# A change to a kernel

A Trainium2 kernel in Tile for eight cores. Each change is traced through the code before it is run; then its result is given, and at the end why.

## The inputs

From the reference program:

~~~python
kernel_name = 'mk_seq_preln_d1_jaxref_r4_da95c1'
_drawn_inputs = setup_float32
def setup_float32(seed: int=0):
    np.random.seed(seed)
    _w = jnp.asarray
    def _L0_attn_setup():
        import jax, jax.numpy as jnp
        import numpy as np
        B, S, D = (4, 512, 256)
        key = jax.random.key(0)
        k1, k2, k3, k4 = jax.random.split(key, 4)
        x = jax.random.normal(k1, (B, S, D), dtype=jnp.float32)
        Qw = jax.random.normal(k2, (D, D), dtype=jnp.float32) / 40
        Kw = jax.random.normal(k3, (D, D), dtype=jnp.float32) / 40
        Vw = jax.random.normal(k4, (D, D), dtype=jnp.float32) / 40
        return {'x': x, 'Qw': Qw, 'Kw': Kw, 'Vw': Vw}
    _L0_attn_in = _L0_attn_setup()
    def _L0_ffn_setup():
        import jax, jax.numpy as jnp
        import numpy as np
        D_IN, D_H, D_OUT = (256, 256, 256)
        D_MOE = 1024
        N_EXPERTS = 8
        TOP_K = 2
        key = jax.random.key(0)
        ks = jax.random.split(key, 10)
        s = lambda d: 1.0 / np.sqrt(d)
        x = jax.random.normal(ks[0], (2, 512, D_IN), dtype=jnp.float32)
        W_in = jax.random.normal(ks[1], (D_IN, D_H), dtype=jnp.float32) * s(D_IN)
        b_in = jnp.zeros((D_H,), jnp.float32)
        W_gate = jax.random.normal(ks[2], (D_H, N_EXPERTS), dtype=jnp.float32) * s(D_H)
        b_gate = jnp.zeros((N_EXPERTS,), jnp.float32)
        W1 = jax.random.normal(ks[3], (N_EXPERTS, D_H, D_MOE), dtype=jnp.float32) * s(D_H)
        b1 = jnp.zeros((N_EXPERTS, D_MOE), jnp.float32)
        W2 = jax.random.normal(ks[4], (N_EXPERTS, D_MOE, D_H), dtype=jnp.float32) * s(D_MOE)
        b2 = jnp.zeros((N_EXPERTS, D_H), jnp.float32)
        W_out = jax.random.normal(ks[5], (D_H, D_OUT), dtype=jnp.float32) * s(D_H)
        b_out = jnp.zeros((D_OUT,), jnp.float32)
        return {'x': x, 'W_in': W_in, 'b_in': b_in, 'W_gate': W_gate, 'b_gate': b_gate, 'W1': W1, 'b1': b1, 'W2': W2, 'b2': b2, 'W_out': W_out, 'b_out': b_out}
    _L0_ffn_in = _L0_ffn_setup()
    _d = {'L0_attn_x': _L0_attn_in['x'], 'L0_attn_Qw': _L0_attn_in['Qw'], 'L0_attn_Kw': _L0_attn_in['Kw'], 'L0_attn_Vw': _L0_attn_in['Vw'], 'L0_ffn_W_in': _L0_ffn_in['W_in'], 'L0_ffn_b_in': _L0_ffn_in['b_in'], 'L0_ffn_W_gate': _L0_ffn_in['W_gate'], 'L0_ffn_b_gate': _L0_ffn_in['b_gate'], 'L0_ffn_W1': _L0_ffn_in['W1'], 'L0_ffn_b1': _L0_ffn_in['b1'], 'L0_ffn_W2': _L0_ffn_in['W2'], 'L0_ffn_b2': _L0_ffn_in['b2'], 'L0_ffn_W_out': _L0_ffn_in['W_out'], 'L0_ffn_b_out': _L0_ffn_in['b_out']}
    _x0 = _d['L0_attn_x']
    _d['L0_attn_x'] = jax.random.normal(jax.random.fold_in(jax.random.key(0), 1), (1, 4096, 256), dtype=_x0.dtype)
    del _x0
    return _d
def setup_float32(seed=0):
    import zlib
    import numpy as np
    out = dict(_drawn_inputs(seed))
    spreads = {'L0_ffn_b_in': (0.0, 0.1),
     'L0_ffn_b_gate': (0.0, 0.1),
     'L0_ffn_b1': (0.0, 0.1),
     'L0_ffn_b2': (0.0, 0.1),
     'L0_ffn_b_out': (0.0, 0.1)}
    factors = {}
    for name, (base, spread) in spreads.items():
        noise = np.random.default_rng([zlib.crc32(name.encode()), seed]).standard_normal(out[name].shape)
        drawn = base * np.exp(spread * noise) if base else spread * noise
        out[name] = jnp.asarray(drawn.astype(out[name].dtype))
    for name, factor in factors.items():
        out[name] = (out[name] * factor).astype(out[name].dtype)
    return out
def setup_inputs():
    return {k: jnp.asarray(v).astype(jnp.bfloat16) for k, v in setup_float32(0).items()}
~~~

## The kernel

This version passes the check below. Parts that the changes do not touch are left out, as marked.

~~~python
import ml_dtypes
import numpy as np
from concourse import bass, mybir
BF = mybir.dt.bfloat16
F32 = mybir.dt.float32
ACT = mybir.ActivationFunctionType
ALU = mybir.AluOpType
AX = mybir.AxisListType
ENG = mybir.EngineType
D = 256
# ... lines 11 to 16 stand in the diff
    for g in gens:
        for _ in g:
            pass
def merge(main, side, lead=0, per=1):
    n = 0
    done = False
    for _ in main:
        n += 1
        if n > lead and not done:
            for _ in range(per):
                if next(side, "end") == "end":
                    done = True
                    break
    for _ in side:
        pass
def kernel(tc, ins, outs):
    nc = tc.nc
    out = outs[0]
    x2d = ins["L0_attn_x"][0]
    k = np.arange(128)[None, :, None]
# ... lines 37 to 42 stand in the diff
        tc.tile_pool(name="const", bufs=1) as cpool,
# ... lines 44 to 49 stand in the diff
        def bank(dt=F32):
            n = 512 if dt == F32 else 1024
            return psp.tile([128, n], dt, tag="bank", name="bank")
        mask = cpool.tile([128, 16], BF, name="mask")
        xo = cpool.tile([128, 4, D], BF, name="xo")
        wq = cpool.tile([128, 2, D], BF, name="wq")
        wk = cpool.tile([128, 2, D], BF, name="wk")
        winT = cpool.tile([128, 2, D], BF, name="winT")
        wv = cpool.tile([128, 2, D], BF, name="wv")
        win = cpool.tile([128, 2, D], BF, name="win")
        wout = cpool.tile([128, 2, D], BF, name="wout")
        wg = cpool.tile([128, 2, NE], BF, name="wg")
        b1r = cpool.tile([64, 128], BF, name="b1r")
        b2 = cpool.tile([NE, D], BF, name="b2")
        bin_c = cpool.tile([128, 2], BF, name="bin_c")
        bin_b = cpool.tile([128, D], BF, name="bin_b")
        bout_b = cpool.tile([128, D], BF, name="bout_b")
        bg_b = cpool.tile([128, NE], BF, name="bg_b")
        xa = [big.tile([128, 4, D + 8], BF, name=f"xa{g}") for g in range(8)]
        xT = [big.tile([128, 2, 512], BF, name=f"xT{g}") for g in range(8)]
        w1 = [big.tile([128, 2, 1024], BF, name=f"w1_{e}") for e in range(NE)]
        w2 = [big.tile([128, 8, D], BF, name=f"w2_{e}") for e in range(NE)]
        def two(ap):
            return ap.rearrange("(c p) n -> p c n", p=128)
        def load_xa(eng, g):
            eng.dma_start(out=xa[g][:, :, 0:D], in_=x2d[512 * g : 512 * (g + 1), :].rearrange("(j p) d -> p j d", p=128))
        def load_xT(g):
            nc.sync.dma_start_transpose(out=xT[g][:], in_=x2d[512 * g : 512 * (g + 1), :])
        nc.scalar.dma_start(out=wk[:], in_=two(ins["L0_attn_Kw"][:, :]))
        nc.scalar.dma_start(out=wq[:], in_=two(ins["L0_attn_Qw"][:, :]))
        nc.sync.dma_start(
            out=xo[:],
            in_=x2d.rearrange("(t p r) d -> p t r d", p=128, r=8)[:, :, bass.ds(pid, 1), :].rearrange("p t r d -> p t (r d)"),
# ... lines 83 to 91 left out
        ident = cpool.tile([128, 128], BF, name="ident")
        identf = cpool.tile([128, 128], F32, name="identf")
        upp = cpool.tile([128, 128], BF, name="upp")
        onesb = cpool.tile([128, 128], BF, name="onesb")
        meanb = cpool.tile([128, 128], BF, name="meanb")
        meanf = cpool.tile([128, 128], F32, name="meanf")
        iot = cpool.tile([128, CAP], BF, name="iot")
        epsc = cpool.tile([128, 1], F32, name="epsc")
        nc.vector.memset(epsc[:], EPS)
        nc.vector.memset(onesb[:], 1.0)
        nc.vector.memset(meanb[:], 1.0 / D)
# ... lines 103 to 108 stand in the diff
            if i:
                nc.gpsimd.memset(t[:, 0 : 16 * i], 0.0)
            pbuf.append(t)
        for g in range(4, 8):
# ... lines 113 to 119 stand in the diff
        nc.sync.dma_start(out=wg[:], in_=two(ins["L0_ffn_W_gate"][:, :]))
        for g in range(4, 8):
            load_xT(g)
        nc.sync.dma_start(out=bin_c[:], in_=ins["L0_ffn_b_in"][:].rearrange("(c p) -> p c", p=128))
        nc.sync.dma_start(out=bin_b[:], in_=ins["L0_ffn_b_in"][:].unsqueeze(0).broadcast_to([128, D]))
        nc.sync.dma_start(out=bg_b[:], in_=ins["L0_ffn_b_gate"][:].unsqueeze(0).broadcast_to([128, NE]))
        nc.sync.dma_start(out=b1r[:], in_=ins["L0_ffn_b1"][:, :].rearrange("e (m p) -> (e m) p", p=128))
        nc.sync.dma_start(out=b2[:], in_=ins["L0_ffn_b2"][:, :])
        for e in range(NE):
            nc.sync.dma_start(out=w1[e][:], in_=two(ins["L0_ffn_W1"][e]))
            nc.sync.dma_start(out=w2[e][:], in_=two(ins["L0_ffn_W2"][e]))
            if e == 2:
                nc.sync.dma_start(out=bout_b[:], in_=ins["L0_ffn_b_out"][:].unsqueeze(0).broadcast_to([128, D]))
                nc.sync.dma_start(out=wout[:], in_=two(ins["L0_ffn_W_out"][:, :]))
        def var256(st, n, pool, tagp):
            dd = pool.tile([128, n], F32, name=tagp + "dd")
            vv = pool.tile([128, n], F32, name=tagp + "vv")
            nc.vector.tensor_tensor(out=dd[:], in0=st[:, :, 1], in1=st[:, :, 4], op=ALU.subtract)
            nc.vector.tensor_tensor(out=vv[:], in0=st[:, :, 2], in1=st[:, :, 5], op=ALU.add)
            nc.vector.tensor_tensor(out=dd[:], in0=dd[:], in1=dd[:], op=ALU.mult)
            nc.vector.scalar_tensor_tensor(out=vv[:], in0=dd[:], scalar=64.0, in1=vv[:], op0=ALU.mult, op1=ALU.add)
# ... lines 141 to 146 stand in the diff
            wkm = cpool.tile([128, 2], F32, name="wkm")
            kp = bank(BF)
            qp = bank(BF)
            for src, ps in ((wk, kp), (wq, qp)):
                for c in range(2):
                    for m in range(2):
                        nc.tensor.transpose(ps[:, m * D + c * 128 : m * D + (c + 1) * 128], src[:, c, m * 128 : (m + 1) * 128], ident[:])
            nc.vector.tensor_reduce(out=wkm[:], in_=kp[:, 0:512].rearrange("p (c n) -> p c n", c=2), axis=AX.X, op=ALU.add)
            nc.scalar.copy(out=wqT[:].rearrange("p c n -> p (c n)"), in_=qp[:, 0:512])
            nc.vector.tensor_scalar(out=wkm[:], in0=wkm[:], scalar1=1.0 / D, scalar2=None, op0=ALU.mult)
            for c in range(2):
                nc.vector.tensor_scalar(out=wkTc[:, c, :], in0=kp[:, c * D : (c + 1) * D], scalar1=wkm[:, c : c + 1], scalar2=1.0 / 16.0, op0=ALU.subtract, op1=ALU.mult)
            aps = bank()
# ... lines 160 to 162 left out
            nc.scalar.copy(out=A[:].rearrange("p c n -> p (c n)"), in_=aps[:])
        def own(h):
            st = work.tile([128, 2, 6], F32, name="sto")
            for i in range(2):
                nc.vector.bn_stats(out=st[:, i, :], in_=xo[:, 2 * h + i, :])
            yield
            vv = var256(st, 2, work, "o")
            me = work.tile([128, 2], F32, name="meo")
            rs = work.tile([128, 2], F32, name="rso")
            nmr = work.tile([128, 2], F32, name="nmr")
            nc.scalar.activation(out=rs[:], in_=vv[:], func=ACT.Ln, bias=epsc[:], scale=1.0 / D)
            nc.vector.tensor_tensor(out=me[:], in0=st[:, :, 1], in1=st[:, :, 4], op=ALU.add)
            nc.scalar.activation(out=rs[:], in_=rs[:], func=ACT.Exp, scale=-0.5)
            yield
            nc.vector.tensor_scalar(out=me[:], in0=me[:], scalar1=0.5, scalar2=None, op0=ALU.mult)
            nc.vector.scalar_tensor_tensor(out=nmr[:], in0=me[:], scalar=-1.0, in1=rs[:], op0=ALU.mult, op1=ALU.mult)
            xn = work.tile([128, 2, D], BF, name="xno")
            nc.vector.tensor_scalar(out=xn[:, 0, :], in0=xo[:, 2 * h, :], scalar1=me[:, 0:1], scalar2=rs[:, 0:1], op0=ALU.subtract, op1=ALU.mult)
            nc.scalar.activation(out=xn[:, 1, :], in_=xo[:, 2 * h + 1, :], func=ACT.Identity, scale=rs[:, 1:2], bias=nmr[:, 1:2])
            xnT = work.tile([128, 2, 256], BF, name="xnoT")
            tps = bank(BF)
            for i in range(2):
                for c in range(2):
                    nc.tensor.transpose(tps[:, c * 256 + i * 128 : c * 256 + (i + 1) * 128], xn[:, i, c * 128 : (c + 1) * 128], ident[:])
            yield
            nc.vector.tensor_copy(out=xnT[:].rearrange("p c n -> p (c n)"), in_=tps[:, 0:512])
            qps = bank()
            for m in range(2):
                for c in range(2):
                    nc.tensor.matmul(qps[:, m * 256 : (m + 1) * 256], lhsT=A[:, c, m * 128 : (m + 1) * 128], rhs=xnT[:, c, :], start=(c == 0), stop=(c == 1))
            yield
            nc.scalar.copy(out=qT[h][:].rearrange("p c n -> p (c n)"), in_=qps[:])
            yield
        opsum = {}
        rs_g = [None] * 8
        lr_g = [None] * 8
        def stats(g):
            st = work.tile([128, 4, 6], F32, name="st")
            for j in range(4):
                nc.vector.bn_stats(out=st[:, j, :], in_=xa[g][:, j, 0:D])
                if j == 1:
                    yield
            yield
            vv = var256(st, 4, work, "s")
            ln = work.tile([128, 4], F32, name="ln")
            rs = cpool.tile([128, 4], F32, name=f"rs{g}")
            lr = cpool.tile([128, 4], F32, name=f"lr{g}")
            rs_g[g] = rs
            lr_g[g] = lr
            nc.scalar.activation(out=ln[:], in_=vv[:], func=ACT.Ln, bias=epsc[:], scale=1.0 / D)
            nc.vector.tensor_scalar(out=lr[:], in0=ln[:], scalar1=-0.5, scalar2=None, op0=ALU.mult)
            nc.scalar.activation(out=rs[:], in_=ln[:], func=ACT.Exp, scale=-0.5)
            nc.scalar.activation(out=xa[g][:, :, D : D + 1], in_=ln[:].unsqueeze(2), func=ACT.Exp, scale=0.5)
            yield
        def attention(h, lag=2):
            nkb = 16 * (h + 1)
            q = []
            def pv(kb, p, off0):
                g, j = divmod(kb, 4)
                for i in range(2):
                    t = 2 * h + i
                    if kb >= 8 * (t + 1):
                        continue
                    if kb == 0:
                        opsum[t] = bank()
                    off = off0[i]
                    nc.tensor.matmul(
                        opsum[t][:, 0 : D + 1],
                        lhsT=p[:, off : off + 128],
                        rhs=xa[g][:, j, 0 : D + 1],
                        start=(kb == 0),
                        stop=(kb == 8 * t + 7),
                    )
            for kb in range(nkb):
                g, j = divmod(kb, 4)
                rk = kb - 16 * h
                sp = bank()
                if rk < 0:
                    lo, n = 0, 256
                    p = work4.tile([128, 256], BF, name="pfull")
                    rel = 0
                    off0 = (0, 128)
                else:
                    lo, n = 16 * rk, 256 - 16 * rk
                    p = pbuf[rk % 8]
                    base = 128 * (rk // 8)
                    rel = lo - base
                    off0 = (0 - base, 128 - base)
                for c in range(2):
                    nc.tensor.matmul(sp[:, 0:n], lhsT=xT[g][:, c, j * 128 : (j + 1) * 128], rhs=qT[h][:, c, lo:256], start=(c == 0), stop=(c == 1))
                nc.scalar.activation(out=p[:, rel : rel + n], in_=sp[:, 0:n], func=ACT.Exp, scale=rs_g[g][:, j : j + 1], bias=lr_g[g][:, j : j + 1])
                if rk >= 0:
                    nc.gpsimd.tensor_tensor(out=p[:, rel : rel + 16], in0=p[:, rel : rel + 16], in1=mask[:], op=ALU.mult)
                q.append((kb, p, off0))
                if len(q) > lag:
                    pv(*q.pop(0))
                yield
            while q:
                pv(*q.pop(0))
                yield
# ... lines 263 to 266 left out
        b1T = cpool.tile([128, 64], F32, name="b1T")
        def prep_weights():
            for src, dst in ((wv, wvc), (win, winc)):
                ps = bank()
                for c in range(2):
                    nc.tensor.matmul(ps[:, 0:D], lhsT=meanb[:], rhs=src[:, c, :], start=(c == 0), stop=(c == 1))
                for c in range(2):
                    nc.vector.tensor_tensor(out=dst[:, c, :], in0=src[:, c, :], in1=ps[:, 0:D], op=ALU.subtract)
                yield
            wgf = cpool.tile([128, 2, NE], F32, name="wgf")
            ps = bank()
            for m in range(2):
                for c in range(2):
                    nc.tensor.matmul(ps[:, m * NE : (m + 1) * NE], lhsT=winT[:, c, m * 128 : (m + 1) * 128], rhs=wg[:, c, :], start=(c == 0), stop=(c == 1))
            nc.vector.tensor_copy(out=wgf[:].rearrange("p c n -> p (c n)"), in_=ps[:, 0 : 2 * NE])
            yield
            ps = bank()
            for c in range(2):
                nc.tensor.matmul(ps[:, 0:NE], lhsT=meanf[:], rhs=wgf[:, c, :], start=(c == 0), stop=(c == 1))
            for c in range(2):
                nc.vector.tensor_tensor(out=wgc[:, c, :], in0=wgf[:, c, :], in1=ps[:, 0:NE], op=ALU.subtract)
            yield
            binr = cpool.tile([128, 2, 128], BF, name="binr")
            for c in range(2):
                nc.gpsimd.tensor_copy(out=binr[:, c, :], in_=bin_c[:, c : c + 1].broadcast_to([128, 128]))
            ps = bank()
            for c in range(2):
                nc.tensor.matmul(ps[:, 0:NE], lhsT=binr[:, c, :], rhs=wg[:, c, :], start=(c == 0), stop=(c == 1))
            nc.vector.tensor_tensor(out=gb[:], in0=ps[:, 0:NE], in1=bg_b[:], op=ALU.add)
            yield
            ps = bank(BF)
            nc.tensor.transpose(ps[:, 0:64], b1r[:], ident[0:64, 0:64])
            nc.vector.tensor_copy(out=b1T[:], in_=ps[:, 0:64])
            yield
# ... lines 301 to 306 stand in the diff
            st = work.tile([128, 2, 6], F32, name="st2")
# ... lines 308 to 313 stand in the diff
                nc.scalar.copy(out=ob[:], in_=opsum[t][:, 0:D])
                nc.vector.reciprocal(out=rden[:, i : i + 1], in_=opsum[t][:, D : D + 1])
                tp = bank(BF)
                for c in range(2):
                    nc.tensor.transpose(tp[:, c * 128 : (c + 1) * 128], ob[:, c * 128 : (c + 1) * 128], ident[:])
                tps.append(tp)
            yield
            yps = []
            for i in range(2):
                oT = work4.tile([128, 2, 128], BF, name="oT")
                nc.vector.tensor_copy(out=oT[:].rearrange("p c n -> p (c n)"), in_=tps[i][:, 0:256])
                yp = bank()
                for c in range(2):
                    nc.tensor.matmul(yp[:, 0:D], lhsT=oT[:, c, :], rhs=wvc[:, c, :], start=(c == 0), stop=(c == 1))
                yps.append(yp)
            yield
            xps = []
            for i in range(2):
                t = 2 * h + i
                nc.vector.scalar_tensor_tensor(out=x2[:, t, :], in0=yps[i][:, 0:D], scalar=rden[:, i : i + 1], in1=xo[:, t, :], op0=ALU.mult, op1=ALU.add)
                xp = bank()
                for c in range(2):
                    nc.tensor.transpose(xp[:, c * 128 : (c + 1) * 128], x2[:, t, c * 128 : (c + 1) * 128], identf[:])
                xps.append(xp)
            yield
            for i in range(2):
                t = 2 * h + i
                nc.vector.bn_stats(out=st[:, i, :], in_=x2[:, t, :])
                nc.scalar.copy(out=x2Tf[:, i].rearrange("p c n -> p (c n)"), in_=xps[i][:, 0:256])
            vv = var256(st, 2, work, "p")
            rs = work.tile([128, 2], F32, name="rs2")
            nc.scalar.activation(out=rs[:], in_=vv[:], func=ACT.Ln, bias=epsc[:], scale=1.0 / D)
            nc.scalar.activation(out=rs[:], in_=rs[:], func=ACT.Exp, scale=-0.5)
            yield
            lp = bank()
            for i in range(2):
                for c in range(2):
                    nc.tensor.matmul(lp[:, i * NE : (i + 1) * NE], lhsT=x2Tf[:, i, c, :], rhs=wgc[:, c, :], start=(c == 0), stop=(c == 1))
            nc.gpsimd.tensor_copy(out=x2Tb[:], in_=x2Tf[:])
            for i in range(2):
                nc.vector.scalar_tensor_tensor(out=lg[:, i, :], in0=lp[:, i * NE : (i + 1) * NE], scalar=rs[:, i : i + 1], in1=gb[:], op0=ALU.mult, op1=ALU.add)
            yield
            m8 = work.tile([128, 2, NE], F32, name="m8")
            ex = work.tile([128, 2, NE], F32, name="ex")
            sel = work.tile([128, 2, NE], BF, name="sel")
            for i in range(2):
                nc.vector.max(out=m8[:, i, :], in_=lg[:, i, :])
            for i in range(2):
                nc.vector.tensor_scalar(out=sel[:, i, :], in0=lg[:, i, :], scalar1=m8[:, i, 1:2], scalar2=None, op0=ALU.is_ge)
            for i in range(2):
                nc.vector.tensor_scalar(out=ex[:, i, :], in0=lg[:, i, :], scalar1=m8[:, i, 0:1], scalar2=None, op0=ALU.subtract)
            nc.scalar.activation(out=ex[:], in_=ex[:], func=ACT.Exp)
            pp = bank()
# ... lines 367 to 377 stand in the diff
                nc.gpsimd.tensor_copy(out=PK[:, i, 0:512].rearrange("p (e s) -> p e s", e=NE), in_=P[:, i, :, 0:64])
                nc.gpsimd.tensor_copy(out=PK[:, i, 512:768].rearrange("p (e s) -> p e s", e=NE), in_=P[:, i, :, 64:96])
                tp = bank()
                for c in range(2):
                    nc.tensor.matmul(tp[:, 0:D], lhsT=x2Tb[:, i, c, :], rhs=winc[:, c, :], start=(c == 0), stop=(c == 1))
                nc.vector.scalar_tensor_tensor(out=tt[:, 2 * h + i, :], in0=tp[:, 0:D], scalar=rs[:, i : i + 1], in1=bin_b[:], op0=ALU.mult, op1=ALU.add)
                yield
            tg = work.tile([128, 2, NE * CAP], BF, name="tg")
            nn = 4 * CAP
            for g in range(2):
                for c in range(2):
                    ps = bank()
                    for i in range(2):
                        nc.tensor.matmul(
                            ps[:, 0:nn],
                            lhsT=tt[:, 2 * h + i, c * 128 : (c + 1) * 128],
                            rhs=P[:, i, 4 * g : 4 * g + 4, :].rearrange("p e s -> p (e s)"),
                            start=(i == 0),
                            stop=(i == 1),
                        )
                    if c == 0:
                        nc.vector.tensor_copy(out=tg[:, c, g * nn : (g + 1) * nn], in_=ps[:, 0:nn])
                    else:
                        nc.scalar.copy(out=tg[:, c, g * nn : (g + 1) * nn], in_=ps[:, 0:nn])
                yield
            routed[h] = [tg]
            nc.vector.tensor_tensor(out=ex[:], in0=ex[:], in1=sel[:], op=ALU.mult)
# ... lines 405 to 411 stand in the diff
            for i in range(2):
                ps = bank(BF)
                for kk in range(6):
                    nc.tensor.transpose(ps[:, kk * 128 : (kk + 1) * 128], PK[:, i, kk * 128 : (kk + 1) * 128], ident[:])
                if i == 0:
                    nc.vector.tensor_copy(out=G[:, :, i, :], in_=ps[:, 0:768].rearrange("p (e s) -> p e s", e=6))
                else:
                    nc.scalar.copy(out=G[:, :, i, :], in_=ps[:, 0:768].rearrange("p (e s) -> p e s", e=6))
                yield
            gp = bank(BF)
            for i in range(2):
                nc.tensor.transpose(gp[0:NE, i * 128 : (i + 1) * 128], gate[:, i, :], ident[:])
            gT = work.tile([NE, 256], BF, name="gT")
            nc.vector.tensor_copy(out=gT[:], in_=gp[0:NE, 0:256])
            sp = bank()
            for kk in range(6):
                for i in range(2):
                    nc.tensor.matmul(sp[:, kk * NE : (kk + 1) * NE], lhsT=PK[:, i, kk * 128 : (kk + 1) * 128], rhs=gate[:, i, :], start=(i == 0), stop=(i == 1))
            gs = work.tile([128, 6], F32, name="gs")
            for kk in range(6):
                w = 64 if kk < 4 else 32
                e0 = 2 * kk if kk < 4 else 4 * (kk - 4)
                for j in range(128 // w):
                    nc.vector.tensor_copy(out=gs[j * w : (j + 1) * w, kk : kk + 1], in_=sp[j * w : (j + 1) * w, kk * NE + e0 + j : kk * NE + e0 + j + 1])
                if kk == 3:
# ... lines 437 to 443 stand in the diff
            mo = []
            hts = {}
            def s1(e):
                hT = work4.tile([128, 8, CAP], BF, name=f"hT{e % 2}")
                hts[e] = hT
                for half in range(2):
                    hp = bank()
                    for mm in range(4):
                        m = half * 4 + mm
                        for c in range(2):
                            nc.tensor.matmul(
                                hp[:, mm * CAP : (mm + 1) * CAP],
                                lhsT=w1[e][:, c, m * 128 : (m + 1) * 128],
                                rhs=tg[:, c, e * CAP : (e + 1) * CAP],
# ... lines 458 to 460 left out
                    for mm in range(4):
                        m = half * 4 + mm
                        bcol = b1T[:, e * 8 + m : e * 8 + m + 1]
                        if half == 0:
                            nc.scalar.activation(out=hT[:, m, :], in_=hp[:, mm * CAP : (mm + 1) * CAP], func=ACT.Relu, bias=bcol)
                        else:
                            nc.vector.tensor_scalar(out=hT[:, m, :], in0=hp[:, mm * CAP : (mm + 1) * CAP], scalar1=bcol, scalar2=0.0, op0=ALU.add, op1=ALU.max)
            def start_mo():
                gT = routed[h][2]
                mo.append(bank())
                for c in range(2):
                    nc.tensor.matmul(mo[0][:, c * 256 : (c + 1) * 256], lhsT=b2[:, c * 128 : (c + 1) * 128], rhs=gT[:], start=(c == 0), stop=False, skip_group_check=True)
            def evac(kk, ep):
                gs = routed[h][1]
                eb = work4.tile([128, D], BF, name="eb")
# ... lines 476 to 491 left out
            def s2main(pr):
                ep = bank()
# ... lines 494 to 498 left out
            def s2rem(qd):
                ep = bank()
# ... lines 501 to 542 left out
            mT = work.tile([128, 2, 256], BF, name="mT")
            nc.vector.tensor_copy(out=mT[:, 0, :], in_=mo[0][:, 0:256])
            nc.scalar.copy(out=mT[:, 1, :], in_=mo[0][:, 256:512])
            for i in range(2):
                t = 2 * h + i
                nc.gpsimd.tensor_tensor(out=x2[:, t, :], in0=x2[:, t, :], in1=bout_b[:], op=ALU.add)
            yield
            for i in range(2):
                t = 2 * h + i
                yp = bank()
                for c in range(2):
                    nc.tensor.matmul(yp[:, 0:D], lhsT=mT[:, c, i * 128 : (i + 1) * 128], rhs=wout[:, c, :], start=(c == 0), stop=(c == 1))
# ... lines 555 to 560 stand in the diff
                    every[h][:].rearrange("p r i d -> p r (i d)"),
                    mine[h][:].rearrange("p i d -> p (i d)"),
                    remote_sem=recv,
                    repeat="R p f -> S p R f",
                )
                cc.wait_inc(recv, inc, acquire=[every[h][:]])
            for i in range(2):
                t = 2 * h + i
                nc.sync.dma_start(
                    out=out[0, 1024 * t : 1024 * (t + 1), :].rearrange("(p r) d -> p r d", r=8),
                    in_=every[h][:, :, i, :],
                )
        def chained(*gs):
            for g in gs:
                yield from g
        make_A()
        o0 = own(0)
        s0 = stats(0)
        next(o0)
        next(s0)
        next(o0)
        next(s0)
# ... lines 583 to 596 stand in the diff
~~~

## The check

Each version is built for the chip and then run in the instruction-level simulator with its race detector on. The run must end, and the outputs must be finite and agree with the reference within bounds. A version can fail by a data race, a semaphore race, a deadlock, NaN or inf, wrong values, a read of memory that it has not written, or a refusal by the build. The simulator fills memory that was never written with NaN and refuses most reads of bytes that still belong to an earlier tile. Tile gives a tile its slot at its first write; tiles of one tag take their slots in the order in which the code first writes them, while other ready work may be reordered; a deadlock over slots is found when the kernel is built.

## Change 1, to the kernel above

~~~diff
--- before.py
+++ after.py
@@ -11,6 +11,8 @@
 NE = 8
 CAP = 96
 EPS = 1e-5
+LIMIT = 96
+SAFE = 60.0
 def input_shard_spec():
     return {}
 def run(*gens):
@@ -37,6 +39,8 @@
     q = np.arange(16)[None, None, :]
     r = np.arange(8)[:, None, None]
     mk_d = nc.inline_tensor((k <= 8 * q + r).astype(ml_dtypes.bfloat16), name="const_mask")
+    qi = 8 * np.arange(512).reshape(4, 128).T[None] + np.arange(8)[:, None, None]
+    qi_d = nc.inline_tensor(qi.astype(np.float32), name="const_qidx")
     nc.scalar.preload_act_table_set("natural_log_exp_and_others")
     pid = nc.sync.partition_id()
     with (
@@ -44,6 +48,7 @@
         tc.tile_pool(name="big", bufs=1) as big,
         tc.tile_pool(name="work", bufs=2) as work,
         tc.tile_pool(name="work4", bufs=4) as work4,
+        tc.tile_pool(name="slowp", bufs=1) as slowp,
         tc.tile_pool(name="ps", bufs=8, space=bass.MemoryType.PSUM) as psp,
         tc.manual_schedule(engines={ENG.PE, ENG.Activation, ENG.DVE, ENG.Pool, ENG.SP}),
     ):
@@ -103,6 +108,8 @@
         nc.vector.memset(meanf[:], 1.0 / D)
         nc.gpsimd.affine_select(out=ident[:], in_=onesb[:], pattern=[[-1, 128]], compare_op=ALU.is_equal, fill=0.0, base=0, channel_multiplier=1)
         nc.gpsimd.dma_start(out=mask[:], in_=mk_d[bass.ds(nc.gpsimd.partition_id(), 1), :, :].rearrange("r k q -> (r k) q"))
+        qidx = cpool.tile([128, 4], F32, name="qidx")
+        nc.gpsimd.dma_start(out=qidx[:], in_=qi_d[bass.ds(nc.gpsimd.partition_id(), 1), :, :].rearrange("r p t -> (r p) t"))
         pbuf = []
         for i in range(8):
             t = big.tile([128, 256], BF, name=f"pb{i}")
@@ -113,7 +120,13 @@
             load_xa(nc.gpsimd, g)
         nc.gpsimd.affine_select(out=upp[:], in_=onesb[:], pattern=[[1, 128]], compare_op=ALU.is_gt, fill=0.0, base=0, channel_multiplier=-1)
         nc.gpsimd.iota(iot[:], pattern=[[1, CAP]], base=1, channel_multiplier=0, allow_small_or_imprecise_dtypes=True)
+        if LIMIT < CAP:
+            nc.gpsimd.memset(iot[:, LIMIT:], 999.0)
         nc.gpsimd.tensor_copy(out=identf[:], in_=ident[:])
+        iow = cpool.tile([128, 32], F32, name="iow")
+        nc.gpsimd.iota(iow[:], pattern=[[1, 32]], base=1, channel_multiplier=0, allow_small_or_imprecise_dtypes=True)
+        thr = cpool.tile([128, 6], F32, name="thr")
+        nc.gpsimd.iota(thr[:], pattern=[[32, 6]], base=LIMIT, channel_multiplier=0, allow_small_or_imprecise_dtypes=True)
         nc.sync.dma_start(out=wv[:], in_=two(ins["L0_attn_Vw"][:, :]))
         nc.sync.dma_start_transpose(out=winT[:], in_=ins["L0_ffn_W_in"][:, :])
         nc.sync.dma_start(out=win[:], in_=two(ins["L0_ffn_W_in"][:, :]))
@@ -141,6 +154,94 @@
             return vv
         A = cpool.tile([128, 2, D], BF, name="A")
         qT = [cpool.tile([128, 2, 256], BF, name=f"qT{h}") for h in range(2)]
+        qmax = cpool.tile([128, 2], F32, name="qmax")
+        bad = cpool.tile([128, 1], mybir.dt.int32, name="bad")
+        oslow = cpool.tile([128, 4, D + 1], F32, name="oslow")
+        def bound(h):
+            sq = work.tile([128, 2, 256], BF, name="sq")
+            nc.gpsimd.tensor_tensor(out=sq[:], in0=qT[h][:], in1=qT[h][:], op=ALU.mult)
+            yield
+            yield
+            ps = bank()
+            for c in range(2):
+                nc.tensor.matmul(ps[:, 0:256], lhsT=onesb[:], rhs=sq[:, c, :], start=(c == 0), stop=(c == 1))
+            nc.vector.tensor_reduce(out=qmax[:, h : h + 1], in_=ps[:, 0:256], axis=AX.X, op=ALU.max)
+            yield
+        def flag_bad():
+            qm = work.tile([128, 1], F32, name="qm")
+            nc.vector.tensor_reduce(out=qm[:], in_=qmax[:], axis=AX.X, op=ALU.max)
+            nc.vector.tensor_scalar(out=bad[:], in0=qm[:], scalar1=(SAFE / 16.0) ** 2, scalar2=0.0, op0=ALU.is_le, op1=ALU.is_equal)
+            yield
+            yield
+        def slow_attention():
+            sa = slowp.tile([128, 2048], F32, tag="sa", name="sa")
+            sb = slowp.tile([128, 4096], BF, tag="sb", name="sb")
+            kio = sa[:, 0:512]
+            s = sa[:, 512:1024]
+            xk = sb[:, 0:1024].rearrange("p (j d) -> p j d", j=4)
+            xn = sb[:, 1024:2052].rearrange("p (j d) -> p j d", j=4)
+            xnT = sb[:, 2064:3088].rearrange("p (c n) -> p c n", c=2)
+            pe = sb[:, 0:512]
+            tp = bank(BF)
+            sp = bank()
+            op = bank()
+            pT = sb[:, 512:1024]
+            qg = slowp.tile([128, 4], F32, name="qg")
+            mrun = slowp.tile([128, 4], F32, name="mrun")
+            nc.gpsimd.iota(kio, pattern=[[1, 512]], base=0, channel_multiplier=0, allow_small_or_imprecise_dtypes=True)
+            nc.vector.tensor_copy(out=qg[:], in_=qidx[:])
+            nc.vector.memset(mrun[:], -1e30)
+            nc.vector.memset(oslow[:], 0.0)
+            with tc.For_i(0, 4096, 512) as k0:
+                nc.sync.dma_start(out=xk, in_=x2d[bass.ds(k0, 512), :].rearrange("(j p) d -> p j d", p=128))
+                st = slowp.tile([128, 4, 6], F32, name="sts")
+                for j in range(4):
+                    nc.vector.bn_stats(out=st[:, j, :], in_=xk[:, j, :])
+                vv = var256(st, 4, slowp, "sl")
+                rs = slowp.tile([128, 4], F32, name="rss")
+                me = slowp.tile([128, 4], F32, name="mes")
+                nc.scalar.activation(out=rs[:], in_=vv[:], func=ACT.Ln, bias=epsc[:], scale=1.0 / D)
+                nc.scalar.activation(out=rs[:], in_=rs[:], func=ACT.Exp, scale=-0.5)
+                nc.vector.tensor_tensor(out=me[:], in0=st[:, :, 1], in1=st[:, :, 4], op=ALU.add)
+                nc.vector.tensor_scalar(out=me[:], in0=me[:], scalar1=0.5, scalar2=None, op0=ALU.mult)
+                nc.vector.memset(xn[:, :, D : D + 1], 1.0)
+                for j in range(4):
+                    nc.vector.tensor_scalar(out=xn[:, j, 0:D], in0=xk[:, j, :], scalar1=me[:, j : j + 1], scalar2=rs[:, j : j + 1], op0=ALU.subtract, op1=ALU.mult)
+                for c in range(2):
+                    for j in range(4):
+                        nc.tensor.transpose(tp[:, c * 512 + j * 128 : c * 512 + (j + 1) * 128], xn[:, j, c * 128 : (c + 1) * 128], ident[:])
+                nc.vector.tensor_copy(out=sb[:, 2064:3088], in_=tp[:])
+                for t in range(4):
+                    for c in range(2):
+                        nc.tensor.matmul(sp[:], lhsT=qT[t // 2][:, c, (t % 2) * 128 : (t % 2 + 1) * 128], rhs=xnT[:, c, :], start=(c == 0), stop=(c == 1))
+                    nc.vector.tensor_scalar(out=s, in0=kio, scalar1=qg[:, t : t + 1], scalar2=-1e30, op0=ALU.is_gt, op1=ALU.mult)
+                    nc.vector.tensor_tensor(out=s, in0=s, in1=sp[:], op=ALU.add)
+                    mn = slowp.tile([128, 1], F32, name="mn")
+                    cr = slowp.tile([128, 1], F32, name="cr")
+                    nc.vector.tensor_reduce(out=mn[:], in_=s, axis=AX.X, op=ALU.max)
+                    nc.vector.tensor_tensor(out=mn[:], in0=mn[:], in1=mrun[:, t : t + 1], op=ALU.max)
+                    nc.vector.tensor_tensor(out=cr[:], in0=mrun[:, t : t + 1], in1=mn[:], op=ALU.subtract)
+                    nc.vector.tensor_copy(out=mrun[:, t : t + 1], in_=mn[:])
+                    nc.scalar.activation(out=cr[:], in_=cr[:], func=ACT.Exp)
+                    nc.vector.tensor_scalar(out=s, in0=s, scalar1=mn[:], scalar2=None, op0=ALU.subtract)
+                    nc.scalar.activation(out=pe, in_=s, func=ACT.Exp)
+                    for j in range(4):
+                        nc.tensor.transpose(tp[:, j * 128 : (j + 1) * 128], pe[:, j * 128 : (j + 1) * 128], ident[:])
+                    nc.vector.tensor_copy(out=pT, in_=tp[:, 0:512])
+                    for j in range(4):
+                        nc.tensor.matmul(op[:, 0 : D + 1], lhsT=pT[:, j * 128 : (j + 1) * 128], rhs=xn[:, j, :], start=(j == 0), stop=(j == 3))
+                    nc.vector.scalar_tensor_tensor(out=oslow[:, t, :], in0=oslow[:, t, :], scalar=cr[:], in1=op[:, 0 : D + 1], op0=ALU.mult, op1=ALU.add)
+                nc.vector.tensor_scalar(out=qg[:], in0=qg[:], scalar1=-512.0, scalar2=None, op0=ALU.add)
+        ALLE = (ENG.PE, ENG.Activation, ENG.DVE, ENG.Pool, ENG.SP)
+        def guard_softmax():
+            r = nc.values_load(bad[0:1, 0:1], engines=ALLE, min_val=0, max_val=1)
+            with tc.If(r != 0):
+                slow_attention()
+        def guard_merge(h):
+            r = nc.vector.value_load(bad[0:1, 0:1], min_val=0, max_val=1)
+            with tc.If(r != 0):
+                for i in range(2):
+                    nc.vector.tensor_copy(out=opsum[2 * h + i][:, 0 : D + 1], in_=oslow[:, 2 * h + i, :])
         def make_A():
             wqT = cpool.tile([128, 2, D], BF, name="wqT")
             wkTc = cpool.tile([128, 2, D], BF, name="wkTc")
@@ -301,6 +402,10 @@
         x2 = cpool.tile([128, 4, D], F32, name="x2")
         tt = cpool.tile([128, 4, D], BF, name="tt")
         routed = {}
+        posk = cpool.tile([128, 4, NE], F32, name="posk")
+        gatek = cpool.tile([128, 4, NE], BF, name="gatek")
+        nmax = cpool.tile([128, 2], F32, name="nmax")
+        nwin = cpool.tile([128, 1], mybir.dt.int32, name="nwin")
         def chain(h):
             x2Tf = work.tile([128, 2, 2, 128], F32, name="x2Tf")
             x2Tb = work.tile([128, 2, 2, 128], BF, name="x2Tb")
@@ -308,6 +413,7 @@
             lg = work.tile([128, 2, NE], F32, name="lg")
             rden = work.tile([128, 2], F32, name="rden")
             tps = []
+            guard_merge(h)
             for i in range(2):
                 t = 2 * h + i
                 ob = work4.tile([128, D], BF, name="ob")
@@ -367,11 +473,14 @@
             nc.tensor.matmul(pp[:, 0:NE], lhsT=upp[:], rhs=sel[:, 0, :], start=True, stop=True)
             nc.tensor.matmul(pp[:, NE : 2 * NE], lhsT=onesb[:], rhs=sel[:, 0, :], start=True, stop=False)
             nc.tensor.matmul(pp[:, NE : 2 * NE], lhsT=upp[:], rhs=sel[:, 1, :], start=False, stop=True)
-            yield
-            pos = work.tile([128, 2, NE], F32, name="pos")
-            nc.vector.scalar_tensor_tensor(out=pos[:], in0=pp[:, 0 : 2 * NE].rearrange("p (i e) -> p i e", i=2), scalar=1.0, in1=sel[:], op0=ALU.add, op1=ALU.mult)
-            P = work.tile([128, 2, NE, CAP], BF, name="P")
-            PK = work.tile([128, 2, NE * CAP], BF, name="PK")
+            for i in range(2):
+                nc.tensor.matmul(pp[:, 2 * NE : 3 * NE], lhsT=onesb[:], rhs=sel[:, i, :], start=(i == 0), stop=(i == 1))
+            yield
+            pos = posk[:, 2 * h : 2 * h + 2, :]
+            nc.vector.scalar_tensor_tensor(out=pos, in0=pp[:, 0 : 2 * NE].rearrange("p (i e) -> p i e", i=2), scalar=1.0, in1=sel[:], op0=ALU.add, op1=ALU.mult)
+            nc.vector.tensor_reduce(out=nmax[:, h : h + 1], in_=pp[:, 2 * NE : 3 * NE], axis=AX.X, op=ALU.max)
+            P = slowp.tile([128, 2, NE, CAP], BF, name="P")
+            PK = slowp.tile([128, 2, NE * CAP], BF, name="PK")
             for i in range(2):
                 for e in range(NE):
                     nc.vector.tensor_scalar(out=P[:, i, e, :], in0=iot[:], scalar1=pos[:, i, e : e + 1], scalar2=None, op0=ALU.is_equal)
@@ -405,7 +514,7 @@
             den = work.tile([128, 2], F32, name="den")
             nc.vector.tensor_reduce(out=den[:], in_=ex[:], axis=AX.X, op=ALU.add)
             nc.vector.reciprocal(out=den[:], in_=den[:])
-            gate = work.tile([128, 2, NE], BF, name="gate")
+            gate = gatek[:, 2 * h : 2 * h + 2, :]
             for i in range(2):
                 nc.vector.tensor_scalar(out=gate[:, i, :], in0=ex[:, i, :], scalar1=den[:, i : i + 1], scalar2=None, op0=ALU.mult)
             G = work.tile([128, 6, 2, 128], BF, name="G")
@@ -437,7 +546,92 @@
                     yield
             routed[h] = [tg, gs, gT, G]
             yield
-        every = [big.tile([128, 8, 2, D], BF, name=f"every{h}") for h in range(2)]
+        def overflow():
+            r = nc.values_load(nwin[0:1, 0:1], engines=ALLE, min_val=0, max_val=6)
+            with tc.If(r != 0):
+                posw = slowp.tile([128, 4, NE], F32, name="posw")
+                nc.vector.tensor_scalar(out=posw[:], in0=posk[:], scalar1=float(-LIMIT), scalar2=None, op0=ALU.add)
+                bt = bank(BF)
+                bk = [bank() for _ in range(2)]
+                moc = [bank(), bank()]
+                eb = slowp.tile([128, D], BF, name="ebw")
+                sa = slowp.tile([128, 4096], BF, tag="sa", name="sa")
+                sb = slowp.tile([128, 4096], BF, tag="sb", name="sb")
+                with tc.For_i(0, r, 1):
+                    P2 = sa[:, 2048:3072].rearrange("p (t e s) -> p t e s", t=4, e=NE)
+                    P2g = sa[:, 0:2048].rearrange("p (t e h s) -> p t e h s", t=4, e=NE, h=2)
+                    tgw = sa[:, 3072:4096].rearrange("p (c e h s) -> p c e h s", c=2, e=NE, h=2)
+                    G2 = sb[:, 0:2048].rearrange("p (k t s) -> p k t s", k=4, t=4)
+                    mw = sb[:, 2048:3072].rearrange("p (c n) -> p c n", c=2)
+                    hTw = [sb[:, 3072 + 512 * j : 3584 + 512 * j].rearrange("p (m s) -> p m s", m=8) for j in range(2)]
+                    nc.gpsimd.memset(sa[:, 0:2048], 0.0)
+                    for t in range(4):
+                        nc.vector.tensor_tensor(
+                            out=P2[:, t],
+                            in0=posw[:, t, :].unsqueeze(2).broadcast_to([128, NE, 32]),
+                            in1=iow[:].unsqueeze(1).broadcast_to([128, NE, 32]),
+                            op=ALU.is_equal,
+                        )
+                    for t in range(4):
+                        nc.vector.tensor_tensor(
+                            out=P2g[:, t, :, t // 2, :],
+                            in0=P2[:, t],
+                            in1=gatek[:, t, :].unsqueeze(2).broadcast_to([128, NE, 32]),
+                            op=ALU.mult,
+                        )
+                    for h in range(2):
+                        for c in range(2):
+                            ps = bk[c]
+                            for i in range(2):
+                                nc.tensor.matmul(ps[:, 0:256], lhsT=tt[:, 2 * h + i, c * 128 : (c + 1) * 128], rhs=P2[:, 2 * h + i].rearrange("p e s -> p (e s)"), start=(i == 0), stop=(i == 1))
+                            if c == 0:
+                                nc.vector.tensor_copy(out=tgw[:, c, :, h, :], in_=ps[:, 0:256].rearrange("p (e s) -> p e s", e=NE))
+                            else:
+                                nc.scalar.copy(out=tgw[:, c, :, h, :], in_=ps[:, 0:256].rearrange("p (e s) -> p e s", e=NE))
+                    for pr in range(4):
+                        ps = bt
+                        for t in range(4):
+                            nc.tensor.transpose(ps[:, t * 128 : (t + 1) * 128], P2g[:, t, 2 * pr : 2 * pr + 2].rearrange("p e h s -> p (e h s)"), ident[:])
+                        nc.scalar.copy(out=G2[:, pr].rearrange("p t s -> p (t s)"), in_=ps[:, 0:512])
+                    for pr in range(4):
+                        hs = []
+                        for j in range(2):
+                            e = 2 * pr + j
+                            hp = bk[j]
+                            for m in range(8):
+                                for c in range(2):
+                                    nc.tensor.matmul(hp[:, m * 64 : (m + 1) * 64], lhsT=w1[e][:, c, m * 128 : (m + 1) * 128], rhs=tgw[:, c, e].rearrange("p h s -> p (h s)"), start=(c == 0), stop=(c == 1))
+                            hT = hTw[j]
+                            nc.vector.tensor_tensor(out=hT, in0=hp[:].rearrange("p (m s) -> p m s", m=8), in1=b1T[:, 8 * e : 8 * e + 8].unsqueeze(2).broadcast_to([128, 8, 64]), op=ALU.add)
+                            nc.scalar.activation(out=hT, in_=hT, func=ACT.Relu)
+                            hs.append(hT)
+                        ep = bk[0]
+                        for m in range(8):
+                            for j in range(2):
+                                nc.tensor.matmul(ep[64 * j : 64 * j + 64, 0:D], lhsT=hs[j][:, m, :], rhs=w2[2 * pr + j][:, m, :], start=(m == 0), stop=(m == 7))
+                        nc.scalar.copy(out=eb[:], in_=ep[:, 0:D])
+                        for c in range(2):
+                            nc.tensor.matmul(moc[c][:], lhsT=eb[:, c * 128 : (c + 1) * 128], rhs=G2[:, pr].rearrange("p t s -> p (t s)"), start=(pr == 0), stop=(pr == 3))
+                    nc.vector.tensor_copy(out=mw[:, 0, :], in_=moc[0][:])
+                    nc.scalar.copy(out=mw[:, 1, :], in_=moc[1][:])
+                    for t in range(4):
+                        yp = bk[t % 2]
+                        for c in range(2):
+                            nc.tensor.matmul(yp[:, 0:D], lhsT=mw[:, c, t * 128 : (t + 1) * 128], rhs=wout[:, c, :], start=(c == 0), stop=(c == 1))
+                        nc.vector.tensor_tensor(out=x2[:, t, :], in0=yp[:, 0:D], in1=x2[:, t, :], op=ALU.add)
+                    nc.vector.tensor_scalar(out=posw[:], in0=posw[:], scalar1=-32.0, scalar2=None, op0=ALU.add)
+        def count_windows():
+            nm = work.tile([128, 1], F32, name="nm")
+            cw = work.tile([128, 6], F32, name="cw")
+            cs = work.tile([128, 1], F32, name="cs")
+            nc.vector.tensor_reduce(out=nm[:], in_=nmax[:], axis=AX.X, op=ALU.max)
+            nc.vector.tensor_scalar(out=cw[:], in0=thr[:], scalar1=nm[:], scalar2=None, op0=ALU.is_lt)
+            nc.vector.tensor_reduce(out=cs[:], in_=cw[:], axis=AX.X, op=ALU.add)
+            nc.vector.tensor_copy(out=nwin[:], in_=cs[:])
+            yield
+            overflow()
+            yield
+        every = [None, None]
         mine = [big.tile([128, 2, D], BF, name=f"mine{h}") for h in range(2)]
         def experts(h):
             tg = routed[h][0]
@@ -555,6 +749,7 @@
                 nc.vector.tensor_tensor(out=mine[h][:, i, :], in0=yp[:, 0:D], in1=x2[:, t, :], op=ALU.add)
             yield
         def gather(h):
+            every[h] = slowp.tile([128, 8, 2, D], BF, tag="sa" if h == 0 else "sb", name=f"every{h}")
             with tc.collective(replica_groups=[list(range(8))], shared_outs=[every[h][:]], sems=1) as cc:
                 (recv,) = cc.sems
                 inc = cc.remote_dma_broadcast_einops(
@@ -583,14 +778,15 @@
         next(o0)
         next(s0)
         run(o0)
-        merge(attention(0), chained(stats(1), stats(2), stats(3), own(1)), lead=0, per=1)
+        merge(attention(0), chained(stats(1), own(1), stats(2), bound(0), stats(3), bound(1), flag_bad()), lead=0, per=2)
+        guard_softmax()
         merge(
             attention(1),
             chained(stats(4), prep_weights(), chain(0), stats(5), stats(6), stats(7)),
             lead=0,
             per=2,
         )
-        merge(experts(0), chain(1), lead=0, per=1)
+        merge(experts(0), chained(chain(1), count_windows()), lead=0, per=1)
         gather(0)
         run(experts(1))
         gather(1)
~~~

### Trace

1. The hunks in order.
   - Constants `LIMIT = 96`, `SAFE = 60.0`, and an inline `[8,128,4]` table of query indices.
   - A pool `slowp` with one buffer per tag.
   - Pool-queue load of `qidx`; iotas into `iow`, `thr`; a memset of `iot` under `LIMIT < CAP`.
   - `bound`, `flag_bad`, `slow_attention`, `guard_softmax`, `guard_merge`; tiles `qmax`, `bad`, `oslow`; banks for the squares and three for the slow path.
   - `posk`, `gatek`, `nmax`, `nwin`; a call of `guard_merge(h)` in `chain`.
   - A third column group in bank `pp`; `P` and `PK` move to `slowp`.
   - `overflow` with five banks and tags `sa`, `sb`; `count_windows`; `every[h]` moves to those tags.
   - The side order and rate of the first merge change; two new calls are placed.

2. Constants. 96 < 96 is false, so `iot` keeps 1..96. `qi` broadcasts (1,128,4) with (8,1,1) to (8,128,4); one row, `(r p) t`, is [128,4], matching `qidx`. `thr` gets 96, 128, ..., 256 and `iow` 1..32. All are written before any reader.

3. Is `rs_g[g]` set when `attention(0)` names it? `stats` has three yields and sets its entry on the third trip. With `per=2`: `stats(1)` takes side trips 1-3, `own(1)` 4-8, `stats(2)` 9-11, `bound(0)` 12-14, `stats(3)` 15-17, `bound(1)` 18-20, `flag_bad` 21-22. kb=4 comes after 8 trips (needs 3), kb=8 after 16 (needs 11), kb=12 after all 22 (needs 17). `bound(1)` follows the `qT[1]` copy in trip 8. All in time.

4. Which way does the guard go? `sq` is [128,2,256] bf16 from SBUF on GpSimd, which is legal. The ones-matmul sums over 256 features, so every partition holds |q|² per query. The limit is 3.75² = 14.06. Weights are normal/40, so each projected entry has spread about 16/40 = 0.4 and a scaled score about 0.4·0.4·16/16 = 0.16; |q| lies near 0.16, far below 3.75. `is_le` gives 1 and `is_equal` 0.0 gives 0, so `bad` = 0 on all partitions. Both columns of `qmax` are written before `flag_bad` reads them, and the slow path is skipped.

5. Could the skipped bodies still break the build? `xn` is columns 1024:2052, 1028 = 4·257; `xnT` 2064:3088 is 2·512; `pe`, `pT` overlay `xk` only after its readers for that trip. `sp` is 512 fp32, one bank; `op` 257. Transposes are bf16 to bf16 banks. `oslow` [128,4,257] matches `opsum[t][:, 0 : D + 1]`. `guard_merge` reads `oslow` only under the condition that wrote it. No operand shape is off.

6. Does `guard_merge` collide with PE? It runs on VectorE alone and touches the `opsum` pair of its own h, whose last `pv` was traced before; for h=0 `attention(1)` is filling banks of tiles 2 and 3. The accesses are ordinary tile accesses, so they are ordered with the producing matmuls and the later `ob` copy.

7. Does the third group in `pp` damage the first two? The groups at columns 0:8 and 8:16 have ended when the third starts with `start=(i == 0)` at 16:24. The Trainium skill's PSUM page states that such a start clears the bank's written-bits and leaves the data. No later matmul adds to 0:16, so positions survive. The total group gives the routed count per expert; the max goes to `nmax[:, h]`.

8. What is `nwin`? 256 tokens times 2 choices over 8 experts is 64 on average. The passing version had no place for ranks above 96, so an appreciable excess would have dropped tokens; the counts evidently stay within 96 or the loss is tolerable. With counts at most 96 every `thr < nm` is 0, and `nwin` = 0. If some core exceeds 96, `overflow` handles ranks 97 upward: `posw` = pos − 96 compared with 1..32. Whether `mine[0]` has then already read `x2` depends on the left-out yields of `experts`; that matters only with windows.

9. Slots of `slowp`, one buffer each. `sa`: slow attention, overflow, `every[0]`. `sb`: slow attention, overflow, `every[1]`. Each earlier user ends inside its `If`, before the next first write. Sizes are 2048·4 = 4096·2 = 8·2·256·2 = 8192 B. `P`, `PK` of h=0 have their last reads in `chain(0)`, which the second merge exhausts before `chain(1)`. No cycle there.

10. Can a peer write into `every[0]` while this core still uses `sa`? Formerly that memory had no other user. `tc.collective` names it in `shared_outs`, and the collective's peers wait for ready signals; the tile's own release precedes its use there. The question closes on that mechanism.

11. PSUM. At `guard_softmax` `opsum[0]`, `opsum[1]` are live and three banks are added: five. At `overflow` `chain(1)` has drained; five banks join `mo[0]` and whatever experts hold over a yield. Up to two such pieces makes eight, which fits; the lines that fix it are left out. Inside `overflow`, `ep` halves lie on partitions 0-63 and 64-127, separate quadrants, so interleaved starts do not clear each other.

12. SBUF bytes. `big` 104960; `const` about 31808, of which 4640 is new; `work` 2·14848 = 29696; `work4` 4·5120 = 20480; `slowp` 16384 + 6144 + about 992 = 23520. Sum 210464 against roughly 208 KiB = 212992. Before, the same count gives about 208864, since `every` (16384) and double `P`, `PK` (12288) leave. Growth is about 1600 B with some 2500 B left; left-out tiles could eat part of that, but nothing printed passes the limit.

13. In-order queues. SP's load of `bad` stands behind all weight loads in trace order, so it holds back none of them. Pool's `sq` needs only `qT`; the later Pool work comes after. PE's `bound` matmul waits on Pool, whose preceding mask products wait on already issued PE and ScalarE work.

14. `gate` and `pos` become views of `gatek`, `posk` indexed `[:, i, :]` as before, with the same dtypes; each h has its own rows.

15. Weighing. The riskiest new access is the remotely written `every[0]` over the `sa` slot, closed by `shared_outs=[every[h][:]]` and the slot order. Possible but unproved are bank pressure at `overflow` and the narrow SBUF margin. No fault is certain; with both guards at zero the numbers follow the old path, so a pass is forecast.

Verdict before the run: it passes the check (chance of passing: 73 in 100).

### Result

The version passed the check.

## Why change 1 passed

A near version deadlocked:

~~~text
concourse.bass_interp.DeadlockException: Deadlock detected!
Tile bank_612 (needed by I-568, BassTileConditionalBlock from kernel.py::239) is waiting for a slot of tag 'bank' (without tag= or offset=, a tile's tag is its name) of pool 'ps' (bufs=8); only 2 of that tag's slots are held (by bank_382, bank_384), but this control-flow block can't start until as many are free as its body uses.
If the tiles on a line above must be live at the same time, raise bufs= for their tag or give some of them another tag.
Core 0, ins I-729, InstMatmult from kernel.py::354 deadlocked waiting for instruction I-568, BassTileConditionalBlock from kernel.py::239 to start in instruction I-729
[cut]
~~~

From that version to this one (the hunks that bear on the fault; 5 others are left out):

~~~diff
--- before.py
+++ after.py
@@ -183,4 +183,7 @@
             xnT = sb[:, 2064:3088].rearrange("p (c n) -> p c n", c=2)
             pe = sb[:, 0:512]
+            tp = bank(BF)
+            sp = bank()
+            op = bank()
             pT = sb[:, 512:1024]
             qg = slowp.tile([128, 4], F32, name="qg")
@@ -205,5 +208,4 @@
                 for j in range(4):
                     nc.vector.tensor_scalar(out=xn[:, j, 0:D], in0=xk[:, j, :], scalar1=me[:, j : j + 1], scalar2=rs[:, j : j + 1], op0=ALU.subtract, op1=ALU.mult)
-                tp = bank(BF)
                 for c in range(2):
                     for j in range(4):
@@ -211,5 +213,4 @@
                 nc.vector.tensor_copy(out=sb[:, 2064:3088], in_=tp[:])
                 for t in range(4):
-                    sp = bank()
                     for c in range(2):
                         nc.tensor.matmul(sp[:], lhsT=qT[t // 2][:, c, (t % 2) * 128 : (t % 2 + 1) * 128], rhs=xnT[:, c, :], start=(c == 0), stop=(c == 1))
@@ -225,9 +226,7 @@
                     nc.vector.tensor_scalar(out=s, in0=s, scalar1=mn[:], scalar2=None, op0=ALU.subtract)
                     nc.scalar.activation(out=pe, in_=s, func=ACT.Exp)
-                    pp = bank(BF)
                     for j in range(4):
-                        nc.tensor.transpose(pp[:, j * 128 : (j + 1) * 128], pe[:, j * 128 : (j + 1) * 128], ident[:])
-                    nc.vector.tensor_copy(out=pT, in_=pp[:, 0:512])
-                    op = bank()
+                        nc.tensor.transpose(tp[:, j * 128 : (j + 1) * 128], pe[:, j * 128 : (j + 1) * 128], ident[:])
+                    nc.vector.tensor_copy(out=pT, in_=tp[:, 0:512])
                     for j in range(4):
                         nc.tensor.matmul(op[:, 0 : D + 1], lhsT=pT[:, j * 128 : (j + 1) * 128], rhs=xn[:, j, :], start=(j == 0), stop=(j == 3))
~~~

The place where it could most easily have broken is `guard_softmax()`. It stands where `opsum[0]` and `opsum[1]` are full and still wait for `chain(0)`, so two of the eight slots of tag `bank` are taken. The message states the deciding rule: a control-flow block cannot start until as many slots are free as its body uses. This holds although `bad` is 0 on these inputs and the arm never executes.

Now `slow_attention` takes `tp = bank(BF)`, `sp = bank()` and `op = bank()` once, before `tc.For_i`, and reuses `tp` for the transposes of `pe`. That is three banks, and 2 + 3 = 5 fits in 8.

The near version called `bank` inside the body: one `tp`, then `sp`, `pp` and `op` in each of four unrolled `t` trips, 1 + 12 = 13 tiles. The message shows only two slots held, by `bank_382` and `bank_384` (`opsum[0]` and `opsum[1]`, the only banks written before the guard whose readers come after it), so six were free and the block I-568 still could not start: its 13 tiles use more than six slots. The matmul I-729 then waited for it. The holders are freed only by readers in `chain(0)`, which come later, so nothing could free a slot. That deadlock gave no program. The slow arm's own arithmetic is not run on these inputs.

On a chip. No chip run of this version is shown, and a pass in the simulator leaves that open.

The trace in hindsight. The forecast was right. Step 11 decided it: "opsum[0], opsum[1] are live and three banks are added: five"; the near version's message shows the same two holders. The trace does not name the rule that a block reserves its body's banks before it starts. The recounts hold: side trips 3, 11 and 17 against 8, 16 and 22; limit 14.0625; |q| near 0.16; new `const` bytes 4640; `slowp` 23520; growth 1600; about 2,400 bytes below about 212,800. Step 8 left it at counts within 96 or a tolerable loss, and no count is printed. Step 11's bank count at `overflow` and step 12's margin rested partly on left-out lines. The pass settles that both fit at build; it does not exercise the slow arm.

To carry over. When a conditional fallback is added to a Tile kernel, compare, tag by tag, the slots its body uses with those free where the block stands, even if the arm is never taken. Tiles created in unrolled trips can raise that use as far as `bufs=`, while a one-slot tag such as `mn`, created four times, still needs only its one slot.
